# Flamingo block: gated masked cross-attention, then gated SiLU feed-forward

A Trainium2 kernel in raw Bass, and a series of changes to it. Each change is traced through the code, then its result is given.

The kernel walks `NB` blocks of 512 rows: layer-norm statistics, queries, scores against the context keys, softmax, values, output projection and a tanh-gated residual stored to `x_mid`. A second phase reads `x_mid` back for the gated feed-forward. Each engine has its own instruction list inside one `Block`: `sp` issues most loads and stores, `pe` the matmuls into PSUM, `act` the exponentials and high-part copies, `dve` the maxima, sums and low parts, and `pool` the probabilities and inverse standard deviations. Most matmul operands are split into a high and a low float32r part, and `CROSS` lists the three products that are kept. Named semaphores order everything: `s0_full` and `s1_full` count score units, `t_full` probability transposes, and `m_full` and `m_free` products written to and drained from `m_bank`.

## The inputs

The reference program's inputs, by name, type and shape:

~~~text
x: float32 [2, 2048, 512]
ctx_1024: float32 [2, 77, 512]
g_xattn: float32 [1]
g_ffn: float32 [1]
L0_xattn_Wq: float32 [512, 512]
L0_xattn_Wk: float32 [512, 512]
L0_xattn_Wv: float32 [512, 512]
L0_xattn_Wo: float32 [512, 512]
L0_ffn_w_gate: int32 [1536, 512]
L0_ffn_w_up: int32 [1536, 512]
L0_ffn_w_down: int32 [512, 1536]
~~~

## The kernel

This version passes the check below. Parts that the changes do not touch are left out, as marked.

~~~python
import concourse.bass as bass
from concourse import mybir
from contextlib import ExitStack
def flamingo_gated_block(
    nc: bass.Bass,
    x: bass.AP,
    x_t: bass.AP,
    ctx_t: bass.AP,
    g_xattn: bass.AP,
    g_ffn: bass.AP,
    wq_t: bass.AP,
    wk_t: bass.AP,
    wv_t: bass.AP,
    wo_t: bass.AP,
    w_gate_t: bass.AP,
    w_up_t: bass.AP,
    w_down_t: bass.AP,
    w_var: bass.AP,
    x_mid: bass.AP,
    out: bass.AP,
):
    f32, f32r, i32 = mybir.dt.float32, mybir.dt.float32r, mybir.dt.int32
    ALU = mybir.AluOpType
    ACT = mybir.ActivationFunctionType
    AX = mybir.AxisListType
    P = 128
    B, SQ, D = x.shape
    SK = ctx_t.shape[1] // B
    HID = w_gate_t.shape[1]
    H, HD = 16, 32
    SCALE = HD ** -0.5
    NEG = -1e30
    EPS = 1e-5
    W_SCALE = 1.0 / 127.0
    KD = D // P
    TT = 4
    TB = TT * P
    NB = B * SQ // TB
    BPB = SQ // TB
    HG = P // HD
    G = H // HG
    GK = HG * SK
    UH = H // 2
    HK = UH * SK
    SH = 2 * (GK - 2 * P)
    CS = [0, P, 2 * P, 2 * P + SH, 3 * P + SH]
    CU = len(CS)
    NC = 2 * CU
    NV = 3 * G
    MH = HID // P
    EXACT = 2.0 ** 10
    NP = NB // 2
    WARM, BRIDGE = 8, 3
    FIRST = (2, 3, 0, 1)
    PT = 2 * TT
    KH = KD // 2
    HH = MH // 2
    NT = B * SQ // P
    x_f = x.rearrange("b s d -> (b s) d").rearrange("(n t p) d -> n p t d", p=P, t=TT)
    xt_f = x_t.rearrange("(k p) (n c) -> n p k c", p=P, c=TB)
# ... lines 61 to 70 left out
    def t_base(n):
        return 12 * n
    M_Q1 = 4
    def m_base(n):
        return M_Q1 + 4 + 12 * (n - 1) - (4 if isinstance(n, int) and n == NB else 0)
    def h_base(n):
        return 8 + 8 * (n - 1)
    T_P2 = t_base(NB)
    M_LAST = m_base(NB)
    M_P2 = M_LAST + 8
    H_LAST = h_base(NB - 1) + 4
    ctx = ExitStack()
    with ctx:
        def sb(name, shape, dt=f32, where=ctx):
            return where.enter_context(nc.sbuf_tensor(name, shape, dt))
        def sem(name):
            return ctx.enter_context(nc.semaphore(name))
# ... lines 88 to 131 left out
        with ExitStack() as b1:
            e = sb("e", [P, 2, H, SK], f32, b1)
            V = sb("V", [P, B, 2, NV, P], f32r, b1)
            K = sb("K", [P, B, 2, G, GK], f32r, b1)
# ... lines 136 to 183 left out
        psum = ctx.enter_context(nc.psum_tensor("psum", [P, 8, 512], f32))
# ... lines 185 to 270 left out
        V_PLACES = v_places()
        P_PARTS = ((0, 4), (4, 4), (8, 2))
        def too_wide(eng):
            eng.wait_ge(wide_ready, 1)
            return eng.value_load(wide[0:1, 0:1], min_val=0, max_val=1) == 1
        TURNED, FORMED = (B11, B12, B22, B21), (T1, T2, T3, T4)
        HI_ORDER, LO_ORDER, XB_ORDER = (B11, T1, B21, T2, T3, T4, B22), (T1, T3, T2, T4), (B11, B21, B22)
        def nth(order, q, j):
            return len(order) * q + order.index(j) + 1
# ... lines 280 to 284 left out
        def xv_parts(j):
            return xv[:, j, 0], xv[:, j, 1], xy[:, j, 1]
        def pair_of(bank):
            return psum[:, bank:bank + 2, :]
        block = ctx.enter_context(nc.Block())
        @block.sync
        def _(sp):
            def load_x(n, first=False):
                if not first:
                    sp.wait_ge(bn_done, 4 * n)
                    sp.sem_inc(sp_passed, 1)
                for t in range(TT):
                    sp.dma_start(x_ln[:, t, :], x_f[n, :, t, :]).then_inc(x_in[t], 16)
            def load_xs(n):
                for k in range(KD):
                    sp.wait_ge(x_lo, 4 * (n - 1) + k + 1)
                    sp.sem_inc(sp_passed, 1)
                    sp.dma_start(xs[:, k, :], xt_f[n, :, k, :]).then_inc(xs_in[k], 16)
            def load_x2(q, i):
                sp.dma_start(x2[:, 2 * i:2 * i + 2, :], mid_f[2 * q + i // 2, :, 2 * (i % 2):2 * (i % 2) + 2, :])\
                    .then_inc(x2_in[i // 2], 16)
            def load_acc(p, i):
                sp.dma_start(acc[:, 2 * i:2 * i + 2, :], mid_f[2 * p + i // 2, :, 2 * (i % 2):2 * (i % 2) + 2, :])\
                    .then_inc(acc_in[i], 16)
            def fetch(n, j):
                sp.dma_start(raw[:, j, 0], gate_f[n - 1, j]).then_inc(raw_in[j], 16)
                sp.dma_start(raw[:, j, 1], up_f[n - 1, j]).then_inc(raw_in[j], 16)
            def keep(n, j, more):
                sp.wait_ge(var_built, 2 * n - 1 + j)
                sp.sem_inc(sp_passed, 1)
                sp.dma_start(var_f[n - 1, j], stage[:, A22:, :, :].bitcast(f32).rearrange("p v k h -> p (v k h)"))\
                    .then_inc(var_out, 16)
                if more:
                    fetch(n + 1, j)
            def load_w(i):
                sp.dma_start(ring[:, i % 3].bitcast(f32).rearrange("p v k h -> p (v k h)"), w_var[i % MH])\
                    .then_inc(w_in[i % 3], 16)
            def residual(n, first=False, ahead=False, keeps=((), ())):
                for t in range(TT):
                    if not first:
                        sp.wait_ge(mid_out[t], 16 * (n - 1))
                    sp.dma_start(x_res[:, t, :], x_f[n - 1, :, t, :]).then_inc(res_in[t], 16)
                if ahead:
                    load_x(n + 2)
                for more in keeps[0]:
                    keep(n - 1, 1, more)
                for t in range(TT):
                    sp.wait_ge(m_free, m_base(n) + 5 + t)
                    sp.dma_start(mid_f[n - 1, :, t, :], x_res[:, t, :]).then_inc(mid_out[t], 16)
                    if ahead and t == 1:
                        load_xs(n + 2)
                for more in keeps[1]:
                    keep(n, 0, more)
            for k in range(KD // 2):
                sp.dma_start(wq_stage[:, k, :], wq_t[k * P:(k + 1) * P, :]).then_inc(wq_in[k], 16)
            sp.dma_start(ctx_stage[:, :, :], ctx_t.rearrange("(k p) n -> p k n", p=P)).then_inc(ctx_in, 16)
            for k in range(KD // 2):
                sp.dma_start(xs[:, k, :], xt_f[0, :, k, :]).then_inc(xs_in[k], 16)
            load_x(0, first=True)
            sp.dma_start(wv_stage[:, :, :], wv_t.rearrange("(k p) n -> p k n", p=P)).then_inc(wv_in, 16)
            sp.dma_start(x_res[:, :, :], wo_t.rearrange("(k p) n -> p k n", p=P)).then_inc(wo_in, 16)
            load_xs(1)
            load_x(1)
            sp.wait_ge(v_zero, B)
            for b in range(B):
# ... lines 350 to 354 left out
                for odd, c, j, row, key, rows in V_PLACES:
                    sp.dma_start(to[row:row + rows, :, odd, c, j * HD:(j + 1) * HD],
                                 of[key:key + rows, :, odd, j * HD:(j + 1) * HD]).then_inc(v_in[b], 16)
            load_xs(2)
            sp.wait_ge(wo_split, 2)
# ... lines 360 to 368 left out
            residual(NB - 1, keeps=((False,), ()))
            sp.wait_ge(s1_full, 4 * NB)
            sp.wait_ge(var_out, 16 * MH)
            for i in range(3):
                load_w(i)
            residual(NB)
            for t in range(TT):
                sp.wait_ge(mid_out[t], 16 * NB)
            def load_down(i):
                sp.dma_start(raw_d[:, i % 4], down_f[i]).then_inc(rd_in, 16)
# ... lines 379 to 427 left out
        def _(pool):
            steps = [0]
            def step(ins):
                steps[0] += 1
                ins.then_inc(const_step, 1)
                pool.wait_ge(const_step, steps[0])
            def select(t, pattern, base, channel, fill, op):
                step(nc.gpsimd.affine_select(out=t, in_=t, compare_op=op, fill=fill, base=base,
                                             pattern=pattern, channel_multiplier=channel))
            nc.gpsimd.memset(half[:, :], -0.5).then_inc(half_ready, 1)
            nc.gpsimd.memset(minus[:, :], -1.0).then_inc(half_ready, 1)
            nc.gpsimd.memset(avg[:, :], 1.0 / D).then_inc(avg_ready, 1)
            step(nc.gpsimd.memset(ident[:, :], 0.0))
# ... lines 441 to 450 left out
            def score_scale(n):
# ... lines 452 to 454 left out
                pool.wait_ge(var_eps, n + 1)
                nc.gpsimd.tensor_tensor(q_scale[:, :], rstd[:, :], half[:, :], ALU.pow).then_inc(scale_ready, 1)
            def x_low_t(n, ks):
                for k in ks:
                    pool.wait_ge(x_hi, 4 * n + k + 1)
                    nc.gpsimd.tensor_tensor(xT[:, 1, k, :], xs[:, k, :], xT[:, 0, k, :].bitcast(f32),
                                            ALU.subtract).then_inc(x_lo, 1)
            def weigh(n, t, u):
# ... lines 463 to 465 left out
                nc.gpsimd.tensor_tensor(e[:, t % 2, hs], e[:, t % 2, hs],
                                        rden[:, t % 2, hs].unsqueeze(2).to_broadcast([P, UH, SK]),
                                        ALU.mult).then_inc(p_ready, 1)
            def probabilities(n, t):
                weigh(n, t, 0)
                weigh(n, t, 1)
            step(nc.gpsimd.memset(causal[:, :, :], 0.0))
            nc.gpsimd.affine_select(out=causal[:, :, :], in_=causal[:, :, :], compare_op=ALU.is_ge, fill=NEG, base=0,
                                    pattern=[[0, HG], [-1, SK]], channel_multiplier=1).then_inc(mask_built, 1)
            nc.gpsimd.tensor_copy(ident_r[:, :], ident[:, :]).then_inc(consts_ready, 1)
            pool.wait_ge(mask_built, 1)
            nc.gpsimd.tensor_copy(causal_r[:, :, :], causal[:, :, :]).then_inc(consts_ready, 1)
            for v in v_full:
                nc.gpsimd.memset(v[:, :, :], 0.0).then_inc(v_zero, 1)
# ... lines 480 to 505 left out
            for b in range(1, B):
                v_low_rows(b)
            def build(n, j, first=False):
                st = [stage[:, v] for v in range(8)]
                done = 10 * (n - 1) + 5 * j
# ... lines 511 to 529 left out
                nc.gpsimd.tensor_tensor(st[S4], st[A12].bitcast(f32), st[S2].bitcast(f32), ALU.subtract)\
                    .then_inc(var_built, 1)
            def block(n, ahead, first=False):
                probabilities(n, 0)
                x_low_t(n + 1, (0, 1))
# ... lines 535 to 547 left out
            def rstd_ahead(i):
                c = slice((i % 2) * TT, (i % 2 + 1) * TT)
                pool.wait_ge(stats2_ready, 4 * i + 4)
                nc.gpsimd.tensor_scalar(rstd2[:, c], mv2[:, c, 1], 1.0, EPS, ALU.mult, ALU.add).then_inc(var2_eps, 1)
                pool.wait_ge(var2_eps, i + 1)
                nc.gpsimd.tensor_tensor(rstd2[:, c], rstd2[:, c], half[:, :], ALU.pow).then_inc(rstd2_ready, 1)
            def xv_low(q, j, unread):
                hi, lo, full = xv_parts(j)
                pool.wait_ge(xv_hi, nth(HI_ORDER, q, j))
                pool.wait_ge(v_formed, nth(FORMED, q, unread))
                nc.gpsimd.tensor_tensor(lo, full, hi.bitcast(f32), ALU.subtract).then_inc(xv_lo, 1)
# ... lines 559 to 563 left out
            def normalise_first(i):
                c = slice(TT * i, TT * i + TT)
                nc.gpsimd.tensor_scalar(nmean2[:, c], mv2[:, c, 0], -1.0, 0.0, ALU.mult, ALU.add).then_inc(nmean_ready, 1)
                pool.wait_ge(nmean_ready, i + 1)
                pool.wait_ge(rstd2_ready, i + 1)
                for t in range(TT):
                    at = TT * i + t
                    nc.gpsimd.tensor_scalar(x2[:, at, :], x2[:, at, :], nmean2[:, at:at + 1], rstd2[:, at:at + 1],
                                            ALU.add, ALU.mult).then_inc(x2_normed0, 1)
            rstd_ahead(0)
            rstd_ahead(1)
# ... lines 575 to 586 left out
            def convert(i):
                pool.wait_ge(rd_in, 64 if i < 4 else 96)
                nc.gpsimd.tensor_copy(w_d[:, 2 * i:2 * i + 2, :], raw_d[:, i % 4]).then_inc(rd_used, 1)
# ... lines 590 to 612 left out
        def _(act):
            for k in range(KD // 2, KD):
                act.dma_start(wq_stage[:, k, :], wq_t[k * P:(k + 1) * P, :]).then_inc(wq_in[k], 16)
            act.dma_start(wk_stage[:, :, :], wk_t.rearrange("(k p) n -> p k n", p=P)).then_inc(wk_in, 16)
            for k in range(KD // 2, KD):
                act.dma_start(xs[:, k, :], xt_f[0, :, k, :]).then_inc(xs_in[k], 16)
            act.dma_start(gates[:, 0:1], g_xattn).then_inc(gates_in, 16)
            act.dma_start(gates[:, 1:2], g_ffn).then_inc(gates_in, 16)
            def split_hi(arrived, dst, src, count=16):
                act.wait_ge(arrived, count)
                nc.scalar.activation(dst, src, ACT.Copy).then_inc(w_hi, 1)
            def k_high(m):
# ... lines 625 to 630 left out
                last.then_inc(k_hi, 1)
            def v_high(b):
                act.wait_ge(v_in[b], 16 * len(V_PLACES))
                nc.scalar.activation(V[:, B - 1 - b, 0], v_full[b][:, :, :], ACT.Copy).then_inc(v_hi, 1)
            def wo_high(j):
                split_hi(wo_in, wo[:, 0, 2 * j:2 * j + 2], x_res[:, 2 * j:2 * j + 2, :])
# ... lines 637 to 646 left out
            def m_high(i, slot, dst):
                act.wait_ge(m_full, i + 1)
                nc.scalar.activation(dst, m_bank[slot % 2][:, :], ACT.Copy).then_inc(m_hi, 1)
            def exp0(n, t):
                act.wait_ge(scale_ready, n + 1)
                act.wait_ge(s0_shifted, 4 * n + t + 1)
                nc.scalar.activation(e[:, t % 2, 0:UH, :], e[:, t % 2, 0:UH, :], ACT.Exp, scale=q_scale[:, t:t + 1])\
                    .then_inc(exp0_done, 1)
            def exp1(n, t, between=None):
                act.wait_ge(nmx_ready, 4 * n + t + 1)
                for h in range(UH):
                    last = nc.scalar.activation(
                        e[:, t % 2, UH + h, :], s_bank[1][:, h // HG, (h % HG) * SK:(h % HG + 1) * SK], ACT.Exp,
                        bias=nmx[:, t % 2, h:h + 1], scale=q_scale[:, t:t + 1], accum_out=den[:, t % 2, UH + h:UH + h + 1])
                    if h == UH // 2 - 1 and between is not None:
                        between()
                last.then_inc(exp1_done, 1)
            def wq_high(k):
                split_hi(wq_centred, wq[:, 0, k], wq_stage[:, k, :], k + 1)
# ... lines 666 to 678 left out
            def query0(i):
                m_high(i, i, qT[:, 0, FIRST[i], :])
# ... lines 681 to 684 left out
            def first_block():
                def p(t, r):
                    p_high(0, t, r, 3 * t + r)
                def q(m):
                    m_high(M_Q1 + m, m, qT[:, 0, m, :])
                exp1(0, 0, lambda: query0(2))
                query0(3)
                x_high_t(1, 0)
                x_high_t(1, 1)
                exp1(0, 1)
                exp0(0, 0)
                x_high_t(1, 2)
                x_high_t(1, 3)
                p(0, 0)
                exp0(0, 1)
                p(0, 1)
                p(0, 2)
                exp1(0, 2, lambda: p(1, 0))
                p(1, 1)
                exp0(0, 2)
                act.wait_ge(s0_full, TT)
                q(0)
                p(1, 2)
                exp1(0, 3, lambda: p(2, 0))
                p(2, 1)
                exp0(0, 3)
                q(1)
                v_high(0)
                p(2, 2)
                q(2)
                p(3, 0)
                p(3, 1)
                q(3)
                p(3, 2)
                v_high(1)
            def step(n, query):
                def p(t, r):
                    p_high(n, t, r, 3 * t + r)
                def weighted(m):
                    m_high(m_base(n) + m, m, aT[:, 0, m, :])
                exp0(n, 0)
                weighted(0)
                exp1(n, 0, lambda: weighted(1))
                weighted(2)
                weighted(3)
                if query:
                    for k in range(KD):
                        x_high_t(n + 1, k)
                q_at = m_base(n) + 8
                def q(m):
                    if query:
                        m_high(q_at + m, m, qT[:, 0, m, :])
                for t in (1, 2):
                    p(t - 1, 0)
                    exp0(n, t)
                    p(t - 1, 1)
                    exp1(n, t)
                    p(t - 1, 2)
                p(2, 0)
                exp0(n, 3)
                p(2, 1)
                exp1(n, 3, lambda: q(0))
                p(2, 2)
                if not query:
                    act.wait_ge(var_out, 16 * MH)
                    xv_copy(0, B11, b11_at)
                q(1)
                q(2)
                p(3, 0)
                q(3)
                p(3, 1)
                if not query:
                    b12_copy(0)
                p(3, 2)
# ... lines 759 to 857 left out
        def _(dve):
            def stats(n, t):
                if t == 0 and not (isinstance(n, int) and n == 0):
                    dve.wait_ge(var_eps, n)
                dve.wait_ge(x_in[t], 16 * n + 16)
                nc.vector.bn_stats(bn[:, t, :], x_ln[:, t, :]).then_inc(bn_done, 1)
                dve.wait_ge(bn_done, 4 * n + t + 1)
                dve.sem_inc(dve_passed, 1)
                nc.vector.bn_aggr(mv[:, t, :], bn[:, t, :]).then_inc(stats_ready, 1)
# ... lines 867 to 873 left out
            def p_low(n, t, r, at):
                c = slice(t * P, (t + 1) * P)
                first, parts = P_PARTS[r]
                rr = slice(first, first + parts)
                t_low(t_base(n) + at, at, pT[:, 1, rr, c], pT[:, 0, rr, c], parts)
# ... lines 879 to 882 left out
            def v_low(n, m):
                m_low(h_base(n) + m + 1, m, aT[:, 1, m, :], aT[:, 0, m, :])
            def q_low(hi_count, m):
                m_low(hi_count, m, qT[:, 1, m, :], qT[:, 0, m, :])
            def unit(u):
                return s_bank[u][:, :, 0:GK].rearrange("p g (h k) -> p g h k", h=HG)
            def shift0(n, t):
                dve.wait_ge(s0_full, 4 * n + t + 1)
                nc.vector.reduce_max(mx[:, t % 2, 0:UH], unit(0), AX.X).then_inc(mx0_done, 1)
                dve.wait_ge(mx0_done, 4 * n + t + 1)
                for g in range(2):
                    last = nc.vector.tensor_tensor(
                        e[:, t % 2, g * HG:(g + 1) * HG, :], unit(0)[:, g],
                        mx[:, t % 2, g * HG:(g + 1) * HG].unsqueeze(2).to_broadcast([P, HG, SK]), ALU.subtract)
                last.then_inc(s0_shifted, 1)
            def shift1(n, t):
                dve.wait_ge(s1_full, 4 * n + t + 1)
                nc.vector.reduce_max(mx[:, t % 2, UH:H], unit(1), AX.X).then_inc(mx1_done, 1)
                dve.wait_ge(scale_ready, n + 1)
                dve.wait_ge(mx1_done, 4 * n + t + 1)
                nc.vector.scalar_tensor_tensor(nmx[:, t % 2, :], mx[:, t % 2, UH:H], q_scale[:, t:t + 1],
                                               minus[:, :], ALU.mult, ALU.mult).then_inc(nmx_ready, 1)
            def shift(n, t):
                shift0(n, t)
                shift1(n, t)
            def slot_free(n, t):
                if t >= 2:
                    dve.wait_ge(t_full, t_base(n) + 3 * (t - 1))
                else:
                    dve.wait_ge(t_full, t_base(n) - 3 + 3 * t)
            def denominator0(n, t):
                dve.wait_ge(exp0_done, 4 * n + t + 1)
                nc.vector.reduce_sum(den[:, t % 2, 0:UH], e[:, t % 2, 0:UH, :], AX.X).then_inc(sum_done, 1)
                dve.wait_ge(sum_done, 4 * n + t + 1)
                nc.vector.reciprocal(rden[:, t % 2, 0:UH], den[:, t % 2, 0:UH]).then_inc(rden0_ready, 1)
            def denominator1(n, t):
                dve.wait_ge(exp1_done, 4 * n + t + 1)
                nc.vector.reciprocal(rden[:, t % 2, UH:H], den[:, t % 2, UH:H]).then_inc(rden1_ready, 1)
            def residual(n, t):
                dve.wait_ge(m_full, m_base(n) + 5 + t)
                dve.wait_ge(res_in[t], 16 * n)
                nc.vector.scalar_tensor_tensor(x_res[:, t, :], m_bank[t % 2][:, :], gate_t[:, 0:1], x_res[:, t, :],
                                               ALU.mult, ALU.add).then_inc(m_free, 1)
            def k_low(m):
                dve.wait_ge(k_hi, FIRST.index(m) + 1)
                for j in range(HG):
                    rows = slice(j * HD, (j + 1) * HD)
                    c = slice(j * SK, (j + 1) * SK)
                    last = nc.vector.tensor_tensor(K[rows, :, 1, m, c],
                                                   psum[rows, m, 0:B * SK].rearrange("p (b s) -> p b s", b=B),
                                                   K[rows, :, 0, m, c].bitcast(f32), ALU.subtract)
                last.then_inc(k_split, 1)
            def x_low_t(k):
                dve.wait_ge(x_hi, k + 1)
                nc.vector.tensor_tensor(xT[:, 1, k, :], xs[:, k, :], xT[:, 0, k, :].bitcast(f32), ALU.subtract)\
                    .then_inc(x_lo, 1)
            def wq_low(k):
                split_lo(k + 1, wq[:, 1, k], wq_stage[:, k, :], wq[:, 0, k])
            def centre(k):
                nc.vector.tensor_tensor(wq_stage[:, k, :], wq_stage[:, k, :], t_bank[1][:, :], ALU.subtract)\
                    .then_inc(wq_centred, 1)
            def query0(i):
                m_low(i + 1, i, qT[:, 1, FIRST[i], :], qT[:, 0, FIRST[i], :])
            dve.wait_ge(wq_mean, 1)
            centre(0)
            centre(1)
            wq_low(0)
            centre(2)
            wq_low(1)
            centre(3)
            x_low_t(0)
            wq_low(2)
            x_low_t(1)
            x_low_t(2)
            wq_low(3)
            x_low_t(3)
            stats(0, 0)
            stats(0, 1)
            k_low(2)
            k_low(3)
            query0(0)
            query0(1)
            stats(0, 2)
            stats(0, 3)
            def first_block():
                def p(t, r):
                    p_low(0, t, r, 3 * t + r)
                def v_copy(b):
                    dve.wait_ge(vk_full, b + 1)
                    nc.vector.tensor_copy(v_keys[0:SK, b], t_bank[b][0:SK, :]).then_inc(vk_free, 1)
                def q(m):
                    q_low(5 + m, m)
                shift1(0, 0)
                v_copy(0)
                k_low(0)
                k_low(1)
                query0(2)
                stats(1, 0)
                stats(1, 1)
                denominator1(0, 0)
                query0(3)
                stats(1, 2)
                stats(1, 3)
                shift1(0, 1)
                shift0(0, 0)
                denominator1(0, 1)
                denominator0(0, 0)
                v_copy(1)
                shift0(0, 1)
                p(0, 0)
                denominator0(0, 1)
                p(0, 1)
                p(0, 2)
                slot_free(0, 2)
                shift1(0, 2)
                shift0(0, 2)
                p(1, 0)
                denominator1(0, 2)
                p(1, 1)
                denominator0(0, 2)
                slot_free(0, 3)
                shift0(0, 3)
                p(1, 2)
                shift1(0, 3)
                q(0)
                p(2, 0)
                stats(2, 0)
                stats(2, 1)
                denominator1(0, 3)
                p(2, 1)
                denominator0(0, 3)
                q(1)
                p(2, 2)
                stats(2, 2)
                stats(2, 3)
                q(2)
                p(3, 0)
                p(3, 1)
                q(3)
                p(3, 2)
                dve.wait_ge(gates_tanh, 1)
                nc.vector.tensor_scalar(gate_ffn[:, :], gate_t[:, 1:2], 0.5 * W_SCALE ** 3, None, ALU.mult)\
                    .then_inc(gate_ready, 1)
            def stats2(i, t):
                at = TT * (i % 2) + t
                if t == 0:
                    dve.wait_ge(x2_in[i % 2], 32 * (i // 2 + 1))
                nc.vector.bn_stats(bn2[:, at, :], x2[:, at, :]).then_inc(bn2_done, 1)
                dve.wait_ge(bn2_done, TT * i + t + 1)
                nc.vector.bn_aggr(mv2[:, at, :], bn2[:, at, :]).then_inc(stats2_ready, 1)
            def normalise2(i, tiles=range(TT)):
                dve.wait_ge(rstd2_ready, i + 1)
                for t in tiles:
                    at = TT * (i % 2) + t
                    nc.vector.tensor_scalar(x2[:, at, :], x2[:, at, :], mv2[:, at, 0:1], rstd2[:, at:at + 1],
                                            ALU.subtract, ALU.mult).then_inc(x2_normed, 1)
            def form(q, j):
                lo = xy[:, j, 1]
                if j == T1:
                    dve.wait_ge(b12_kept, q + 1)
                    dve.wait_ge(xb_full, nth(TURNED, q, B11))
                    ins = nc.vector.tensor_tensor(lo, b12[:, :, :], pair_of(b11_at), ALU.subtract)
                if j == T2:
                    dve.wait_ge(xb_full, nth(TURNED, q, B22))
                    dve.wait_ge(v_formed, nth(FORMED, q, T1))
                    ins = nc.vector.tensor_tensor(lo, pair_of(b22_at), xy[:, T1, 1], ALU.subtract)
                if j == T3:
                    ins = nc.vector.tensor_tensor(lo, pair_of(b22_at), b12[:, :, :], ALU.subtract)
                if j == T4:
                    dve.wait_ge(xb_full, nth(TURNED, q, B21))
                    dve.wait_ge(v_formed, nth(FORMED, q, T2))
                    ins = nc.vector.tensor_tensor(lo, pair_of(b21_at), xy[:, T2, 1], ALU.subtract)
                ins.then_inc(v_formed, 1)
            def xv_low(q, j, bank):
                dve.wait_ge(xv_hi, nth(HI_ORDER, q, j))
                nc.vector.tensor_tensor(xv[:, j, 1], pair_of(bank), xv[:, j, 0].bitcast(f32), ALU.subtract)\
                    .then_inc(xb_lo, 1)
            def step(n, query, ahead):
                def p(t, r):
                    p_low(n, t, r, 3 * t + r)
                def st(t):
                    if ahead and t < TT:
                        stats(n + 2, t)
                    elif query and not ahead:
                        stats2(t // TT, t % TT)
                def q(m):
                    if query:
                        q_low(h_base(n) + 5 + m, m)
                slot_free(n, 0)
                shift(n, 0)
                for m in range(G):
                    v_low(n, m)
                    if m == 0:
                        denominator0(n, 0)
                    if m == 1:
                        denominator1(n, 0)
                slot_free(n, 1)
# ... lines 1080 to 1105 left out
                st(2)
                q(0)
                if not query:
                    residual(n, 2)
                denominator1(n, 3)
                p(2, 2)
                if not query:
                    residual(n, 3)
                st(3)
                if not query:
                    xv_low(0, B11, b11_at)
                q(1)
                st(4)
                q(2)
                st(5)
                p(3, 0)
                st(6)
                q(3)
                st(7)
                p(3, 1)
                p(3, 2)
                if not query:
                    form(0, T1)
            first_block()
            with dve.Fori(1, NB - 2) as n:
                step(n, True, True)
            step(NB - 2, True, False)
            step(NB - 1, False, False)
            for m in range(G):
                m_low(H_LAST + m + 1, m, aT[:, 1, m, :], aT[:, 0, m, :])
                if m == 1:
                    form(0, T2)
                if m == 2:
                    form(0, T3)
            xv_low(0, B21, b21_at)
            residual(NB, 0)
            form(0, T4)
# ... lines 1143 to 1162 left out
            def silu1(i):
                dve.wait_ge(tanh1_done, i + 1)
                nc.vector.scalar_tensor_tensor(th1[:, :], th1[:, :], 1.0, psum[:, set_a[i % 2], :],
                                               ALU.add, ALU.mult).then_inc(silu1_done, 1)
            def hidden1(i):
                dve.wait_ge(silu1_done, i + 1)
                dve.wait_ge(c11_done, i + 1)
                nc.vector.tensor_tensor(th1[:, :], th1[:, :], c11[:, i % 2, :], ALU.mult).then_inc(h1_done, 1)
            def upper2(i):
                dve.wait_ge(p3_full, i + 1)
# ... lines 1173 to 1177 left out
            def hidden2(i):
                dve.wait_ge(silu2_done, i + 1)
                dve.wait_ge(c12_done, i + 1)
                nc.vector.tensor_tensor(c12[:, :], c12[:, :], th2[:, :], ALU.mult).then_inc(h2_done, 1)
            def result(p, h, t):
                dve.wait_ge(m_full, M_P2 + 16 * p + PT * h + t + 1)
# ... lines 1184 to 1187 left out
                nc.vector.scalar_tensor_tensor(acc[:, t, :], m_bank[t % 2][:, :], gate_ffn[:, 0:1],
                                               acc[:, t, :], ALU.mult, ALU.add).then_inc(m_free, 1)
            def largest(i, weights):
                nc.vector.reduce_max(w_max[:, i:i + 1], weights, AX.X, apply_absolute_value=True)\
                    .then_inc(w_max_done, 1)
# ... lines 1193 to 1261 left out
            with dve.If(too_wide(dve)):
# ... lines 1263 to 1268 left out
                with dve.Fori(0, NT) as n:
# ... lines 1270 to 1275 left out
                    nc.vector.tensor_scalar(wide_xh[:, :], wide_x[:, :], mv[:, 0, 0:1], rstd[:, 0:1],
                                            ALU.subtract, ALU.mult).then_inc(wide_normed, 1)
                    dve.wait_ge(wide_t, n + 1)
                    nc.vector.tensor_copy(wide_xT[:, :, :].rearrange("p k n -> p (k n)"), t_bank[0][:, :])\
                        .then_inc(wide_xt_ready, 1)
                    for m in range(MH):
# ... lines 1282 to 1286 left out
                        nc.vector.tensor_tensor(wide_h[:, m, :], wide_th[:, m % 2, :],
                                                psum[:, 2 * (m % 2) + 1, 0:P], ALU.mult).then_inc(wide_hid, 1)
                    dve.wait_ge(wide_down, n + 1)
                    nc.vector.scalar_tensor_tensor(wide_x[:, :], m_bank[0][:, :], gate_ffn[:, 0:1], wide_x[:, :],
                                                   ALU.mult, ALU.add).then_inc(wide_result, 1)
        @block.tensor
        def _(pe):
            def product(dst, terms):
                for j, (stat, mov) in enumerate(terms):
                    last = nc.tensor.matmul(dst, stat, mov, start=(j == 0), stop=(j == len(terms) - 1))
                return last
            CROSS = ((0, 0), (1, 0), (0, 1))
            def t_wait(i, always=False):
                if always or not (isinstance(i, int) and i < 2):
                    pe.wait_ge(t_free, i - 1)
# ... lines 1302 to 1304 left out
            def transpose_p(n, t, r, at):
# ... lines 1306 to 1315 left out
                last.then_inc(t_full, 1)
            def query(i, m):
                m_wait(i)
                product(m_bank[m % 2][:, :],
                        [(wq[:, a, k, m * P:(m + 1) * P], xT[:, c, k, :]) for k in range(KD) for a, c in CROSS]
                        ).then_inc(m_full, 1)
            def score_unit(n, t, u, b, masked, rows=None):
                if rows is not None:
                    pe.wait_ge(m_free, rows)
                if isinstance(n, int) and n == 0 and t == 0:
                    pe.wait_ge(k_split, 4 - 2 * u)
                else:
                    pe.wait_ge((s0_shifted, exp1_done)[u], 4 * n + t)
                for g in range(2):
                    m = 2 * u + g
                    terms = [(qT[:, a, m, t * P:(t + 1) * P], K[:, b, c, m, :]) for a, c in CROSS]
                    if masked:
                        terms.append((ident_r[:, :], causal_r[:, :, :].rearrange("p h k -> p (h k)")))
                    last = product(s_bank[u][:, g, 0:GK], terms)
                last.then_inc((s0_full, s1_full)[u], 1)
            def scores(n, t, b, masked, rows=(None, None)):
                score_unit(n, t, 0, b, masked, rows[0])
                score_unit(n, t, 1, b, masked, rows[1])
            def values(i, m, b, split):
                pe.wait_ge(t_free, split)
                m_wait(i)
                product(m_bank[m % 2][:, :],
                        [(V[:, B - 1 - b, a, 3 * m + c, :], pT[:, d, CU * (m // 2) + 2 * (m % 2) + c, :])
                         for c in range(3) for a, d in CROSS]
                        ).then_inc(m_full, 1)
            def project(i, t):
# ... lines 1347 to 1355 left out
            def turn(q, j):
# ... lines 1357 to 1359 left out
                if q:
                    pe.wait_ge(x2_normed, PT * (q - 1) + TT * (half_of + 1))
                else:
                    pe.wait_ge(x2_normed0, TT * (half_of + 1))
                if j == B11:
                    if q:
                        pe.wait_ge(silu1_done, last_i)
                        pe.wait_ge(c11_done, last_i)
                    else:
                        pe.wait_ge(exp1_done, 4 * NB)
                        pe.wait_ge(s0_shifted, 4 * NB)
                if j == B12 and q:
                    pe.wait_ge(c12_done, last_i)
# ... lines 1373 to 1412 left out
            def first_block():
                def p(t, r):
                    transpose_p(0, t, r, 3 * t + r)
                def q(m):
                    query(M_Q1 + m, m)
                def batch_values(b_of):
                    product(t_bank[b_of][0:SK, :],
                            [(ctx_stage[:, k, b_of * SK:(b_of + 1) * SK], wv_stage[:, k, :])
                             for k in range(KD)]).then_inc(vk_full, 1)
                def unit(t, u, rows=None):
                    score_unit(0, t, u, 0, t == 0, rows)
                pe.wait_ge(wv_in, 16)
                batch_values(0)
                unit(0, 1, 2)
                query(2, FIRST[2])
                query(3, FIRST[3])
                unit(1, 1)
                unit(0, 0, 4)
                batch_values(1)
                unit(1, 0)
                unit(2, 1)
                pe.wait_ge(vk_free, B)
                p(0, 0)
                p(0, 1)
                unit(2, 0)
                p(0, 2)
                pe.wait_ge(x_lo, 8)
                q(0)
                p(1, 0)
                p(1, 1)
                unit(3, 0)
                p(1, 2)
                unit(3, 1)
                q(1)
                p(2, 0)
                p(2, 1)
                q(2)
                p(2, 2)
                p(3, 0)
                p(3, 1)
                q(3)
                p(3, 2)
            def step(n, b, b_before, masked, more):
                base = m_base(n)
                def p(t, r):
                    transpose_p(n, t, r, 3 * t + r)
                def o(t):
                    project(base + 4 + t, t)
                def q(m):
                    if more:
                        query(base + 8 + m, m)
                scores(n, 0, b, masked, (base - 2, base))
                for m in range(G):
                    values(base + m, m, b_before, t_base(n) - 2 + min(m, 2))
                scores(n, 1, b, False)
                p(0, 0)
                p(0, 1)
                pe.wait_ge(m_free, base + 4)
                pe.wait_ge(wo_split, 2)
                o(0)
                p(0, 2)
                if more:
                    o(1)
                scores(n, 2, b, False)
                p(1, 0)
                p(1, 1)
                o(2 if more else 1)
                p(1, 2)
                if more:
                    o(3)
                scores(n, 3, b, False)
                p(2, 0)
                p(2, 1)
                if more:
                    pe.wait_ge(x_lo, 4 * n + 8)
                else:
                    o(2)
                q(0)
                p(2, 2)
                if not more:
                    o(3)
                    turn(0, B11)
                    turn(0, B12)
                q(1)
                q(2)
                p(3, 0)
                q(3)
                p(3, 1)
                p(3, 2)
# ... lines 1502 to 1568 left out
            def pair(p, more):
# ... lines 1570 to 1593 left out
                if not more:
                    pe.wait_ge(w_top_done, 1)
                    pe.wait_ge(c11_done, last)
                    nc.tensor.transpose(psum[0:1, set_b[0], 0:P], w_top[:, :], ident[:, :]).then_inc(w_top_row, 1)
                down(p, 1, 0, range(HH - 1, HH))
                down(p, 1, 1, range(HH - 1, HH))
# ... lines 1600 to 1606 left out
            with pe.If(too_wide(pe)):
                with pe.Fori(0, NT) as n:
# ... lines 1609 to 1619 left out
                                           [(wide_gu[:, k, j, m * P:(m + 1) * P], wide_xT[:, k, :])
                                            for k in range(KD)])
                        last.then_inc(wide_gu_full, 1)
                    pe.wait_ge(wide_hid, MH * n + MH)
                    product(m_bank[0][:, :], [(wide_h[:, m, :], wide_d[:, m, :]) for m in range(MH)])\
                        .then_inc(wide_down, 1)
def kernel(**inputs):
    import numpy as np
    import concourse.bacc as bacc
    from concourse.bass_utils import run_bass_kernel_spmd as run
    def t(name):
        return np.ascontiguousarray(np.asarray(inputs[name]).T)
    c = np.asarray(inputs["ctx_1024"])
    x = np.ascontiguousarray(inputs["x"])
    arrays = {
        "x": x,
        "x_t": np.ascontiguousarray(x.reshape(-1, x.shape[2]).T),
        "ctx_t": np.ascontiguousarray(c.reshape(-1, c.shape[2]).T),
        "g_xattn": np.ascontiguousarray(np.broadcast_to(np.asarray(inputs["g_xattn"]).reshape(1, 1), (128, 1))),
        "g_ffn": np.ascontiguousarray(np.broadcast_to(np.asarray(inputs["g_ffn"]).reshape(1, 1), (128, 1))),
        "wq_t": t("L0_xattn_Wq"), "wk_t": t("L0_xattn_Wk"), "wv_t": t("L0_xattn_Wv"), "wo_t": t("L0_xattn_Wo"),
        "w_gate_t": t("L0_ffn_w_gate"), "w_up_t": t("L0_ffn_w_up"), "w_down_t": t("L0_ffn_w_down"),
    }
    nc = bacc.Bacc("TRN2", target_bir_lowering=False, num_devices=1,
                   dynamic_dma_scratch_size=1024)
    args = [nc.dram_tensor(n, a.shape, mybir.dt.from_np(a.dtype), kind="ExternalInput").ap() for n, a in arrays.items()]
    args.append(nc.dram_tensor("w_var", (12, 128, 7 * 2 * 128), mybir.dt.float32, kind="Internal").ap())
    args.append(nc.dram_tensor("x_mid", (x.shape[0] * x.shape[1], x.shape[2]), mybir.dt.float32, kind="Internal").ap())
    args.append(nc.dram_tensor("out", x.shape, mybir.dt.float32, kind="ExternalOutput").ap())
    flamingo_gated_block(nc, *args)
    r = run(nc, [arrays], core_ids=[0])
    return r.results[0]["out"]
~~~

## The check

Each version is built for the chip and then run in the instruction-level simulator with its race detector on. The run must end, and the outputs must be finite and agree with the reference within bounds. A version can fail by a data race (a PSUM bank conflict among them), a semaphore race, a deadlock, NaN or inf, wrong values, a read of memory that it has not written, or a refusal by the build. The simulator fills memory that was never written with NaN and refuses most reads of bytes that still belong to an earlier tile.

## Change 1, to the kernel above

~~~diff
--- before.py
+++ after.py
@@ -45,6 +45,7 @@
     SH = 2 * (GK - 2 * P)
     CS = [0, P, 2 * P, 2 * P + SH, 3 * P + SH]
     CU = len(CS)
+    HP = P // 2
     NC = 2 * CU
     NV = 3 * G
     MH = HID // P
@@ -699,22 +700,23 @@
                 exp0(0, 1)
                 p(0, 1)
                 p(0, 2)
-                exp1(0, 2, lambda: p(1, 0))
+                exp1(0, 2)
+                exp0(0, 2)
+                p(1, 0)
                 p(1, 1)
-                exp0(0, 2)
-                act.wait_ge(s0_full, TT)
+                p(1, 2)
                 q(0)
-                p(1, 2)
-                exp1(0, 3, lambda: p(2, 0))
-                p(2, 1)
+                v_high(0)
+                exp1(0, 3)
                 exp0(0, 3)
                 q(1)
-                v_high(0)
+                p(2, 0)
+                p(2, 1)
+                q(2)
                 p(2, 2)
-                q(2)
                 p(3, 0)
+                q(3)
                 p(3, 1)
-                q(3)
                 p(3, 2)
                 v_high(1)
             def step(n, query):
@@ -900,8 +902,8 @@
                 nc.vector.reduce_max(mx[:, t % 2, UH:H], unit(1), AX.X).then_inc(mx1_done, 1)
                 dve.wait_ge(scale_ready, n + 1)
                 dve.wait_ge(mx1_done, 4 * n + t + 1)
-                nc.vector.scalar_tensor_tensor(nmx[:, t % 2, :], mx[:, t % 2, UH:H], q_scale[:, t:t + 1],
-                                               minus[:, :], ALU.mult, ALU.mult).then_inc(nmx_ready, 1)
+                nc.vector.tensor_scalar(nmx[:, t % 2, :], mx[:, t % 2, UH:H], q_scale[:, t:t + 1], -1.0,
+                                        ALU.mult, ALU.mult).then_inc(nmx_ready, 1)
             def shift(n, t):
                 shift0(n, t)
                 shift1(n, t)
@@ -1326,12 +1328,19 @@
                     pe.wait_ge(k_split, 4 - 2 * u)
                 else:
                     pe.wait_ge((s0_shifted, exp1_done)[u], 4 * n + t)
-                for g in range(2):
-                    m = 2 * u + g
-                    terms = [(qT[:, a, m, t * P:(t + 1) * P], K[:, b, c, m, :]) for a, c in CROSS]
-                    if masked:
-                        terms.append((ident_r[:, :], causal_r[:, :, :].rearrange("p h k -> p (h k)")))
-                    last = product(s_bank[u][:, g, 0:GK], terms)
+                if masked:
+                    for g in range(2):
+                        nc.tensor.matmul(s_bank[u][:, g, 0:GK], ident_r[:, :],
+                                         causal_r[:, :, :].rearrange("p h k -> p (h k)"), start=True, stop=True)
+                for m in (2 * u, 2 * u + 1):
+                    for a, c in CROSS:
+                        for g in range(2):
+                            rows = slice(g * HP, g * HP + HP)
+                            last = nc.tensor.matmul(s_bank[u][:, g, (m % 2) * 2 * SK:(m % 2 + 1) * 2 * SK],
+                                                    qT[rows, a, m, t * P:(t + 1) * P],
+                                                    K[rows, b, c, m, g * 2 * SK:(g + 1) * 2 * SK],
+                                                    start=not masked and a + c == 0, stop=c == 1,
+                                                    skip_group_check=masked)
                 last.then_inc((s0_full, s1_full)[u], 1)
             def scores(n, t, b, masked, rows=(None, None)):
                 score_unit(n, t, 0, b, masked, rows[0])
@@ -1629,6 +1638,9 @@
     from concourse.bass_utils import run_bass_kernel_spmd as run
     def t(name):
         return np.ascontiguousarray(np.asarray(inputs[name]).T)
+    def by_bank(rows):
+        a = np.asarray(rows)
+        return np.ascontiguousarray(a.reshape(2, 2, 2, 64, -1).transpose(0, 2, 1, 3, 4).reshape(a.shape))
     c = np.asarray(inputs["ctx_1024"])
     x = np.ascontiguousarray(inputs["x"])
     arrays = {
@@ -1637,7 +1649,8 @@
         "ctx_t": np.ascontiguousarray(c.reshape(-1, c.shape[2]).T),
         "g_xattn": np.ascontiguousarray(np.broadcast_to(np.asarray(inputs["g_xattn"]).reshape(1, 1), (128, 1))),
         "g_ffn": np.ascontiguousarray(np.broadcast_to(np.asarray(inputs["g_ffn"]).reshape(1, 1), (128, 1))),
-        "wq_t": t("L0_xattn_Wq"), "wk_t": t("L0_xattn_Wk"), "wv_t": t("L0_xattn_Wv"), "wo_t": t("L0_xattn_Wo"),
+        "wq_t": t("L0_xattn_Wq"), "wk_t": t("L0_xattn_Wk"),
+        "wv_t": np.ascontiguousarray(by_bank(inputs["L0_xattn_Wv"]).T), "wo_t": by_bank(t("L0_xattn_Wo")),
         "w_gate_t": t("L0_ffn_w_gate"), "w_up_t": t("L0_ffn_w_up"), "w_down_t": t("L0_ffn_w_down"),
     }
     nc = bacc.Bacc("TRN2", target_bir_lowering=False, num_devices=1,
~~~

The change splits each score matmul into 64-row halves, one per bank, reorders heads through `by_bank`, reschedules `act` in `first_block` without its `s0_full` wait, and computes `nmx` with `tensor_scalar`. Two things are to be checked: whether the head order in `s_bank` matches the permuted `wv_t` and `wo_t`, and whether `q(0)` writes `qT` only after block 0's `score_unit` calls have read it.

Row half `g` of group `m` holds heads 4m + 2g and 4m + 2g + 1, and their scores go to bank `g` from column `(m % 2) * 2 * SK`. In `s_bank[0]`, bank 0 therefore holds heads 0, 1, 4, 5 and bank 1 heads 2, 3, 6, 7; `s_bank[1]` repeats this from head 8. `by_bank` cuts 512 rows into 64-row head pairs and orders them 0, 2, 1, 3, 4, 6, 5, 7, which is the same list. `Wv` and the transposed `Wo` both take it, and `causal_r` is alike for every head, so the slots agree.

`act`'s `q(0)` waits for `m_full` 5, which PE's `q(0)` posts ahead of `unit(3, 0)`, the last block 0 reader of group 0. `act` reaches it behind `p(1, 2)`, the taker of the sixth `t_full`. PE issues that transpose after `unit(3, 0)`, and the Trainium skill's TensorE page says matmuls complete in program order. `q(1)` stands behind `exp0(0, 3)`, hence `shift0(0, 3)` and `s0_full` 4. `q(2)` and `q(3)` stand behind `exp1(0, 3)`, hence `shift1(0, 3)` and `s1_full` 4.

Verdict: it passes the check.

Result: the version passed the check.

## Change 2, to the kernel above

~~~diff
--- before.py
+++ after.py
@@ -45,6 +45,7 @@
     SH = 2 * (GK - 2 * P)
     CS = [0, P, 2 * P, 2 * P + SH, 3 * P + SH]
     CU = len(CS)
+    HP = P // 2
     NC = 2 * CU
     NV = 3 * G
     MH = HID // P
@@ -1326,12 +1327,21 @@
                     pe.wait_ge(k_split, 4 - 2 * u)
                 else:
                     pe.wait_ge((s0_shifted, exp1_done)[u], 4 * n + t)
-                for g in range(2):
-                    m = 2 * u + g
-                    terms = [(qT[:, a, m, t * P:(t + 1) * P], K[:, b, c, m, :]) for a, c in CROSS]
-                    if masked:
-                        terms.append((ident_r[:, :], causal_r[:, :, :].rearrange("p h k -> p (h k)")))
-                    last = product(s_bank[u][:, g, 0:GK], terms)
+                if masked:
+                    for g in range(2):
+                        nc.tensor.matmul(s_bank[u][:, g, 0:GK], ident_r[:, :],
+                                         causal_r[:, :, :].rearrange("p h k -> p (h k)"), start=True, stop=False)
+                for turned in range(2):
+                    for a, c in CROSS:
+                        for half_of in range(2):
+                            g = half_of ^ turned
+                            m = 2 * u + g
+                            rows = slice(half_of * HP, half_of * HP + HP)
+                            keys_of = slice(half_of * 2 * SK, (half_of + 1) * 2 * SK)
+                            last = nc.tensor.matmul(s_bank[u][:, g, keys_of], qT[rows, a, m, t * P:(t + 1) * P],
+                                                    K[rows, b, c, m, keys_of],
+                                                    start=not masked and a + c == 0, stop=c == 1,
+                                                    skip_group_check=masked)
                 last.then_inc((s0_full, s1_full)[u], 1)
             def scores(n, t, b, masked, rows=(None, None)):
                 score_unit(n, t, 0, b, masked, rows[0])
~~~

The change splits each score matmul into two 64-row halves that alternate between the banks of `s_bank[u]`, and writes the causal mask first when `masked`. Two things are to be checked: whether matmuls from different row halves never write one bank at once where `turned` changes, and whether the `start` and `stop` flags keep the mask and each finished half intact in both banks.

With `turned` 0, `g` equals `half_of`: rows 0 to 63 write bank 0 of `s_bank[u]` and rows 64 to 127 write bank 1. With `turned` 1 the banks swap. The first pass ends with term (0, 1) at `half_of` 1: rows 64 to 127, bank 1, the upper `2 * SK` columns. The next instruction is term (0, 0) at `half_of` 0: rows 0 to 63, `g = 0 ^ 1 = 1`, the same bank, the lower `2 * SK` columns. Both write all 128 partitions, and no wait stands between them.

The Trainium skill's TensorE page has matmuls on different row groups running concurrently, and its PSUM page forbids different row tiles in one bank at the same time and leaves the ordering to software. The columns differ, but the bank does not.

The mask and the finished halves stay intact: the mask is started before all terms, and an unmasked second start clears only bits, leaving the finished columns' data. The first call, `unit(0, 1, 2)`, already meets the collision in `s_bank[1][:, 1]`, where both matmuls use group 3. A chip raises `PSUM_COLLISION` there too.

Verdict: it fails with a data race.

Result: the version failed with a data race.

~~~text
PsumBankConflict: PSUM bank conflict (core 0): PE WRITE(psum) and the earlier PE WRITE(psum) both use PSUM bank 3, partitions 0-31, and nothing orders them: the earlier instruction is PE instruction #67 and engine PE is only synchronized with PE instructions through #55. PSUM collision: two Tensor Engine matmuls from different row tiles (stationary operands at SBUF partitions 64 and 0, tiling mode 64x128) write the same PSUM bank quadrant (partitions 0-127 and 0-127) without ordering. The PE array runs different row tiles of one tiling mode concurrently; on trn2 this is NRT error 1004 (PSUM_COLLISION) at 4 or more fp32 columns per matmul and silently wrong sums at 1-2 columns. Order the two with a semaphore wait, or put them on different banks. (neuron-cc's scheduler fences such pairs, in a pass concourse does not run; Tile serializes the accesses to each PSUM bank.)
[cut]
~~~

## Change 3, to the kernel above

~~~diff
--- before.py
+++ after.py
@@ -900,8 +900,8 @@
                 nc.vector.reduce_max(mx[:, t % 2, UH:H], unit(1), AX.X).then_inc(mx1_done, 1)
                 dve.wait_ge(scale_ready, n + 1)
                 dve.wait_ge(mx1_done, 4 * n + t + 1)
-                nc.vector.scalar_tensor_tensor(nmx[:, t % 2, :], mx[:, t % 2, UH:H], q_scale[:, t:t + 1],
-                                               minus[:, :], ALU.mult, ALU.mult).then_inc(nmx_ready, 1)
+                nc.vector.tensor_scalar(nmx[:, t % 2, :], mx[:, t % 2, UH:H], q_scale[:, t:t + 1], -1.0,
+                                        ALU.mult, ALU.mult).then_inc(nmx_ready, 1)
             def shift(n, t):
                 shift0(n, t)
                 shift1(n, t)
@@ -950,20 +950,20 @@
             centre(2)
             wq_low(1)
             centre(3)
-            x_low_t(0)
             wq_low(2)
-            x_low_t(1)
-            x_low_t(2)
             wq_low(3)
-            x_low_t(3)
+            for k in range(KD):
+                x_low_t(k)
             stats(0, 0)
             stats(0, 1)
             k_low(2)
             k_low(3)
+            stats(0, 2)
+            stats(0, 3)
             query0(0)
             query0(1)
-            stats(0, 2)
-            stats(0, 3)
+            k_low(0)
+            k_low(1)
             def first_block():
                 def p(t, r):
                     p_low(0, t, r, 3 * t + r)
~~~

The change computes `nmx` with `tensor_scalar`, regroups `dve`'s `wq_low`, `x_low_t`, `stats` and `query0` calls, and adds `k_low(0)` and `k_low(1)` before `first_block`. Two things are to be checked: whether `psum` banks 0 and 1 hold the key products at every run of `k_low(0)` and `k_low(1)`, and whether `k_split` reaches 4 only when `K` is safe for `score_unit` to read.

`k_low(0)` and `k_low(1)` now run twice on `dve`: before `first_block()` and again inside it after `v_copy(0)`. Both runs read `psum[rows, m, 0:B * SK]`, banks 0 and 1. Each waits for `k_hi` 3 or 4; no `k_high` stands in `act`'s `first_block`, so both counts are posted before it and the early runs can pass. Inside `first_block`, PE first writes `t_bank[0]`, `s_bank[1]` and `m_bank`. The inner `k_low(0)` has always stood behind `v_copy(0)`, `shift1(0, 0)` and `query0(1)`, which consume those buffers, so they are other banks. `unit(0, 0, 4)`, the first writer of `s_bank[0]`, begins with `pe.wait_ge(m_free, 4)`. Only four `m_bank` products exist by then, and the fourth is drained by `query0(3)`, behind the second `k_low(1)` in the strict FIFO of `dve`. The key products are intact at all four reads.

`k_split` reaches 2 after groups 2 and 3, 4 after the early groups 0 and 1, and 6 after the repeats. `unit(0, 1, 2)` needs 2 and reads groups 2 and 3, which are written once. For `unit(0, 0, 4)` the count 4 arrives before the repeats rewrite `K[rows, :, 1, m, c]`, but its `m_free` 4 also puts the repeats behind it. They store the same differences, and no other printed wait uses `k_split`.

Verdict: it passes the check.

Result: the version passed the check.

## Change 4, to the kernel above

~~~diff
--- before.py
+++ after.py
@@ -324,7 +324,7 @@
                     if not first:
                         sp.wait_ge(mid_out[t], 16 * (n - 1))
                     sp.dma_start(x_res[:, t, :], x_f[n - 1, :, t, :]).then_inc(res_in[t], 16)
-                if ahead:
+                if ahead and not first:
                     load_x(n + 2)
                 for more in keeps[0]:
                     keep(n - 1, 1, more)
@@ -332,6 +332,8 @@
                     sp.wait_ge(m_free, m_base(n) + 5 + t)
                     sp.dma_start(mid_f[n - 1, :, t, :], x_res[:, t, :]).then_inc(mid_out[t], 16)
                     if ahead and t == 1:
+                        if first:
+                            load_x(n + 2)
                         load_xs(n + 2)
                 for more in keeps[1]:
                     keep(n, 0, more)
@@ -1005,20 +1007,18 @@
                 p(1, 2)
                 shift1(0, 3)
                 q(0)
-                p(2, 0)
-                stats(2, 0)
-                stats(2, 1)
+                for t in range(TT):
+                    stats(1, t)
                 denominator1(0, 3)
-                p(2, 1)
                 denominator0(0, 3)
                 q(1)
+                p(2, 0)
+                p(2, 1)
+                q(2)
                 p(2, 2)
-                stats(2, 2)
-                stats(2, 3)
-                q(2)
                 p(3, 0)
+                q(3)
                 p(3, 1)
-                q(3)
                 p(3, 2)
                 dve.wait_ge(gates_tanh, 1)
                 nc.vector.tensor_scalar(gate_ffn[:, :], gate_t[:, 1:2], 0.5 * W_SCALE ** 3, None, ALU.mult)\
@@ -1061,10 +1061,14 @@
                 def p(t, r):
                     p_low(n, t, r, 3 * t + r)
                 def st(t):
-                    if ahead and t < TT:
+                    if isinstance(n, int) and n == 1:
+                        stats(n + 1 + t // 2, 2 * (t % 2))
+                        stats(n + 1 + t // 2, 2 * (t % 2) + 1)
+                    elif ahead:
                         stats(n + 2, t)
-                    elif query and not ahead:
-                        stats2(t // TT, t % TT)
+                    elif query:
+                        stats2(t // 2, 2 * (t % 2))
+                        stats2(t // 2, 2 * (t % 2) + 1)
                 def q(m):
                     if query:
                         q_low(h_base(n) + 5 + m, m)
@@ -1115,19 +1119,16 @@
                 if not query:
                     xv_low(0, B11, b11_at)
                 q(1)
-                st(4)
                 q(2)
-                st(5)
                 p(3, 0)
-                st(6)
                 q(3)
-                st(7)
                 p(3, 1)
                 p(3, 2)
                 if not query:
                     form(0, T1)
             first_block()
-            with dve.Fori(1, NB - 2) as n:
+            step(1, True, True)
+            with dve.Fori(2, NB - 2) as n:
                 step(n, True, True)
             step(NB - 2, True, False)
             step(NB - 1, False, False)
@@ -1449,8 +1450,8 @@
                 q(2)
                 p(2, 2)
                 p(3, 0)
+                q(3)
                 p(3, 1)
-                q(3)
                 p(3, 2)
             def step(n, b, b_before, masked, more):
                 base = m_base(n)
~~~

The change moves `load_x(n + 2)` later in the first `residual`, calls `stats(1, t)` where `first_block` called `stats(2, t)`, unrolls `step(1)` with two `stats` calls per `st`, and reorders `p` and `q`. Two things are to be checked: whether `bn_done` and `stats_ready` counts match the blocks their waiters assume, and whether `x_ln` holds the intended block whenever `stats` reads it.

`bn_done` is 4 after `stats(0, t)` and 8 after the `stats(1, t)` calls around `query0(3)` in `first_block`. The new loop runs `stats(1, t)` a second time and takes it from 8 to 12, so 12 no longer means that block 2 was read; `stats_ready` is shifted in the same way. Its inner wait, `4 * n + t + 1`, asks only for 5 to 8, which already holds, so each `bn_aggr` runs without waiting for its own `bn_stats`. That is one fault.

`load_x(2)`, the third load of `x_ln`, waits for `bn_done` 8. The first `stats(1, 3)` posts it, long before the new loop. From then on `sp` may rewrite `x_ln[:, 0, :]` with block 2, raising `x_in[0]` from 32 to 48. The repeated `stats(1, 0)` waits for `16 * n + 16`, which is 32, the count of `load_x(1)`. Nothing orders its `bn_stats` read against the DMA write, so it can see block 1, block 2 or a mixture.

Within `stats`, `bn_stats` stands before `bn_aggr`, so this race on `x_ln` is met first.

Verdict: it fails with a data race.

Result: the version failed with a data race.

~~~text
RaceCondition: Single-core race (core 0)
READ(x_ln) without proper synchronization with prior op WRITE(x_ln) that updates x_in0 to 48, but this READ only waited on x_in0 >= 32. The prior op is SDMA packets on HWDGE queue of SP (qSPDynamicHW) engines 0,1,2,3,4,5,6,7,8,9,10,11,12,13,14,15 (#31 on engine 0).
Prior Instruction I-97 :  SP DMACopy out=[dt.float32@x_ln_set:[[2048, 128], [1, 512]]] in=[dt.float32@x_set+524288:[[512, 128], [1, 512]]] queue=qSPDynamicHW mode=Copy oob_is_err=True cce_op=AluOpType.bypass single_packet=False ant_dge_precooked=True  update:S[x_in0]+=16
Current Instruction I-2935 : DVE BNStats wait:S[x_in0]>=32 out=[dt.float32@bn_set:[[24, 128], [1, 6]]] in=[dt.float32@x_ln_set:[[2048, 128], [1, 512]]]  update:S[bn_done]++1
~~~
